# A change to a kernel

A Trainium2 kernel in raw Bass. Each change is traced through the code before it is run; then its result is given, and at the end why.

## The inputs

From the reference program:

~~~python
kernel_name = 'mk_dlrm_tower_d1_rec_r8_782db6'
~~~

The reference program's inputs, by name, type and shape:

~~~text
dense_ctx: float32 [2048, 16]
ids: int32 [2048, 32]
tbl_0: float32 [125000, 64]
tbl_1: float32 [1000, 64]
tbl_2: float32 [1000, 64]
tbl_3: float32 [1250, 64]
tbl_4: float32 [12500, 64]
tbl_5: float32 [1000, 64]
tbl_6: float32 [1250, 64]
tbl_7: float32 [12500, 64]
tbl_8: float32 [1250, 64]
tbl_9: float32 [1000, 64]
tbl_10: float32 [12500, 64]
tbl_11: float32 [1250, 64]
tbl_12: float32 [125000, 64]
tbl_13: float32 [125000, 64]
tbl_14: float32 [12500, 64]
tbl_15: float32 [12500, 64]
tbl_16: float32 [1000, 64]
tbl_17: float32 [12500, 64]
tbl_18: float32 [1000, 64]
tbl_19: float32 [1250, 64]
tbl_20: float32 [1000, 64]
tbl_21: float32 [12500, 64]
tbl_22: float32 [12500, 64]
tbl_23: float32 [1250, 64]
tbl_24: float32 [1000, 64]
tbl_25: float32 [1250, 64]
tbl_26: float32 [1000, 64]
tbl_27: float32 [1000, 64]
tbl_28: float32 [1000, 64]
tbl_29: float32 [1250, 64]
tbl_30: float32 [1000, 64]
tbl_31: float32 [1250, 64]
W_top1: float32 [544, 512]
b_top1: float32 [512]
W_top2: float32 [512, 256]
b_top2: float32 [256]
W_top3: float32 [256, 1]
L0_rec_kernels: float32 [496, 64, 64]
~~~

## The kernel

This version passes the check below.

~~~python
from contextlib import ExitStack
import concourse.bass as bass
from concourse import mybir
B, F, D = 2048, 32, 64
DENSE, H1, H2 = 16, 512, 256
HALVES = 2
HB = B // HALVES
NB = 512
CH = HB // NB
TILES = HB // 128
STAGES = F // 2
START = 1
P = 128
def pair_index(i, j):
    return i * F - i * (i + 1) // 2 + j - i - 1
def make_slots():
    slots = []
    for s in range(F):
        i = F - 1 - s
        slots.append((s, None))
        slots += [(s, m) for m in range(F // 2 - 1, (i + 1) // 2 - 1, -1)]
    return slots
SLOTS = make_slots()
NS = len(SLOTS)
UNITS = [(s, m) for s, m in SLOTS if m is not None]
NU = len(UNITS)
UNIT_OF = {}
SLOT_OF = []
for _k, (_s, _m) in enumerate(SLOTS):
    if _m is not None:
        UNIT_OF[_k] = len(SLOT_OF)
        SLOT_OF.append(_k)
FIRST = [SLOTS.index((s, None)) for s in range(F)]
UNITS_UPTO = [sum(1 for s, _ in UNITS if s <= t) for t in range(F)]
BLOCK = 32
BLOCKS = NS // BLOCK
ZROWS = 2 * NS
ZIN = ZROWS + DENSE
KC = (ZIN + P - 1) // P
KLAST = ZIN - (KC - 1) * P
KB = 4
KBATCH = NU // KB
KLEAD = 2
REDUCES = NS // 2
NEXT = HALVES - 1
assert HALVES == 2
AHEAD = 2
STAGE_AT = {FIRST[2 * a - 1 - (a >= 8) - (a >= 11)]: a for a in range(AHEAD, STAGES)}
assert len(STAGE_AT) == STAGES - AHEAD
NEXT_AT = {226: 0, 242: 1}
SPLIT_AT = [0] + [FIRST[s] + min(2, sum(1 for t, _ in UNITS if t == s)) for s in range(F - 1)]
def z_row(k, t):
    b, kk = divmod(k, BLOCK)
    return b * 2 * BLOCK + (kk % 2) * BLOCK + 2 * (kk // 2) + t
def dlrm_tower(nc, ids, tables, kmat, dense_t, w1, b1, w2, b2, w3, out):
    fp32, fp32r, i32 = mybir.dt.float32, mybir.dt.float32r, mybir.dt.int32
    ALU = mybir.AluOpType
    ACT = mybir.ActivationFunctionType
    z_dram = nc.dram_tensor("z_scratch", (ZROWS, B), fp32).ap()
    ctx = ExitStack()
    with ctx:
        def sb(name, shape, dt=fp32):
            return ctx.enter_context(nc.sbuf_tensor(name, shape, dt))
        def pb(name, shape, dt=fp32):
            return ctx.enter_context(nc.psum_tensor(name, shape, dt))
        def sem(name):
            return ctx.enter_context(nc.semaphore(name))
        x_t = sb("x_t", [P, HALVES, STAGES, HB])
        idx = sb("idx", [P, F * TILES], i32)
        gathered = sb("gathered", [P, 2, TILES, 2, D])
        x_dup = sb("x_dup", [P, 4, HB])
        x_split = sb("x_split", [P, 2, HB], fp32r)
        k_raw = sb("k_raw", [P, 2, KB * P])
        k_high = sb("k_high", [P, 4, KB * P], fp32r)
        k_low = sb("k_low", [P, 4, KB * P], fp32r)
        prod = sb("prod", [P, 4, HB])
        z_out = sb("z_out", [P, 2, NB])
        ident = sb("ident", [P, P])
        sel = sb("sel", [P, 2 * BLOCK - 2])
        b1_sb = sb("b1_sb", [P, H1 // P])
        b2_sb = sb("b2_sb", [P, H2 // P])
        w3_sb = sb("w3_sb", [P, H2 // P])
        room = x_t[:, 0, :, :].rearrange("p a b -> p (a b)")
        at = [0]
        def take(n):
            at[0] += n
            assert at[0] <= STAGES * HB
            return room[:, at[0] - n:at[0]]
        w1_sb = take(KC * H1).rearrange("p (k n) -> p k n", k=KC)
        w2_sb = take(H1 // P * H2).rearrange("p (k n) -> p k n", k=H1 // P)
        z_sb = take(2 * KC * NB).rearrange("p (r k n) -> p r k n", r=2, k=KC)
        h1_sb = take(2 * (H1 // P) * NB).rearrange("p (r k n) -> p r k n", r=2, k=H1 // P)
        h2_sb = take(2 * (H2 // P) * NB).rearrange("p (r k n) -> p r k n", r=2, k=H2 // P)
        y_sb = gathered[0:1, :, :, :, :].rearrange("p a t f d -> p (a t f d)")[:, 0:B]
        m_ps = pb("m_ps", [P, 2, HB])
        acc = pb("acc", [P, 2, NB])
        tr = pb("tr", [P, CH, NB])
        consts_ready = sem("consts_ready")
        zeroed = sem("zeroed")
        sel_zeroed = sem("sel_zeroed")
        idx_loaded = sem("idx_loaded")
        stage_gathered = [sem(f"stage_gathered{r}") for r in range(2)]
        transposed = sem("transposed")
        xt_ready = sem("xt_ready")
        dup_loaded = [sem(f"dup_loaded{r}") for r in range(4)]
        x_high_ready = sem("x_high_ready")
        x_ready = sem("x_ready")
        k_loaded = [sem(f"k_loaded{r}") for r in range(2)]
        k_high_ready = sem("k_high_ready")
        k_ready = sem("k_ready")
        unit_done = sem("unit_done")
        prod_ready = sem("prod_ready")
        reduced = sem("reduced")
        z_ready = sem("z_ready")
        z_stored = [sem(f"z_stored{r}") for r in range(2)]
        small_loaded = sem("small_loaded")
        pool_turn = sem("pool_turn")
        dup_started = sem("dup_started")
        store_started = sem("store_started")
        weights_loaded = sem("weights_loaded")
        z_loaded = [sem(f"z_loaded{r}") for r in range(2)]
        h1_ready = sem("h1_ready")
        h2_ready = sem("h2_ready")
        y_summed = sem("y_summed")
        y_ready = sem("y_ready")
        y_stored = sem("y_stored")
        STAGE_INCS = (STAGES // 2) * 2 * TILES * 16
        MLP = B // NB
        STORES = [len(range(r, BLOCKS, 2)) for r in range(2)]
        h1_summed = sem("h1_summed")
        h2_summed = sem("h2_summed")
        def h1_ps(c, n):
            return m_ps[:, n // 2, (n % 2) * NB:(n % 2 + 1) * NB]
        def h2_ps(c, n):
            return acc[:, n, :]
        def y_ps(c):
            return tr[0:1, c % 2, :]
        block = ctx.enter_context(nc.Block())
        @block.gpsimd
        def _(pool):
            nc.gpsimd.memset(ident[:], 0.0).then_inc(zeroed, 1)
            pool.wait_ge(zeroed, 1)
            nc.gpsimd.affine_select(out=ident[:], in_=ident[:], compare_op=ALU.not_equal, fill=1.0,
                                    base=0, pattern=[[-1, P]], channel_multiplier=1).then_inc(consts_ready, 1)
            def load_ids(h, after):
                for r in range(2) if after else ():
                    pool.wait_ge(stage_gathered[r], h * STAGE_INCS)
                    pool.sem_inc(pool_turn, 1)
                pool.dma_start(idx[:], ids[h, :, :]).then_inc(idx_loaded, 16)
                pool.wait_ge(idx_loaded, 16 * h + 16)
                pool.sem_inc(pool_turn, 1)
            def gather(h, a, first=False):
                if not first:
                    pool.wait_ge(transposed, (h * STAGES + a - 1) * CH + START)
                    pool.sem_inc(pool_turn, 1)
                for t in range(TILES):
                    for f in range(2):
                        field = 2 * (STAGES - 1 - a) + f
                        col = (2 * a + f) * TILES + t
                        nc.gpsimd.indirect_dma_start(
                            out=gathered[:, a % 2, t, f, :], out_offset=None, in_=tables[field],
                            in_offset=bass.IndirectOffsetOnAxis(ap=idx[:, col:col + 1], axis=0),
                        ).then_inc(stage_gathered[a % 2], 16)
            load_ids(0, False)
            for a in range(AHEAD):
                gather(0, a, first=True)
            with pool.Fori(0, HALVES) as h:
                for a in range(AHEAD, STAGES):
                    gather(h, a)
                with pool.If(h < HALVES - 1):
                    load_ids(NEXT, True)
                    for a in range(AHEAD):
                        gather(NEXT, a)
        @block.sync
        def _(sp):
            sp.dma_start(b1_sb[:], b1).then_inc(small_loaded, 16)
            sp.dma_start(b2_sb[:], b2).then_inc(small_loaded, 16)
            sp.dma_start(w3_sb[:], w3).then_inc(small_loaded, 16)
            with sp.Fori(0, HALVES) as h:
                def load_k(kb):
                    sp.wait_ge(k_ready, h * KBATCH + (kb - 1 if kb >= 2 else 0) + START)
                    for half in range(2):
                        sp.dma_start(k_raw[half * D:half * D + D, kb % 2, :],
                                     kmat[:, kb * KB * P:(kb + 1) * KB * P]).then_inc(k_loaded[kb % 2], 16)
                def dup_x(s):
                    i = F - 1 - s
                    sp.wait_ge(x_ready, h * F + (s - 3 if s >= 4 else 0) + START)
                    sp.sem_inc(dup_started, 1)
                    sp.wait_ge(reduced, h * REDUCES + (FIRST[s - 4] // 2 + 1 if s >= 4 else 0) + START)
                    sp.sem_inc(dup_started, 1)
                    sp.wait_ge(xt_ready, h * (CH * STAGES) + CH * (s // 2 + 1) + START)
                    sp.sem_inc(dup_started, 1)
                    lo = (i % 2) * D
                    for half in range(2):
                        sp.dma_start(x_dup[half * D:half * D + D, s % 4, :],
                                     x_t[lo:lo + D, h, s // 2, :]).then_inc(dup_loaded[s % 4], 16)
                def store_z(b):
                    sp.wait_ge(z_ready, h * BLOCKS + b + 1 + START)
                    sp.sem_inc(store_started, 1)
                    for g in range(4):
                        row = b * 2 * BLOCK + (g // 2) * BLOCK
                        sp.dma_start(z_dram[row:row + BLOCK, bass.ds(h * HB + (g % 2) * NB, NB)],
                                     z_out[g * BLOCK:(g + 1) * BLOCK, b % 2, :]).then_inc(z_stored[b % 2], 16)
                for kb in range(KLEAD):
                    load_k(kb)
                for s in range(2 * AHEAD):
                    dup_x(s)
                for k in range(NS):
                    if k in STAGE_AT:
                        dup_x(2 * STAGE_AT[k])
                        dup_x(2 * STAGE_AT[k] + 1)
                    u = UNIT_OF.get(k)
                    if u is not None and u % KB == 0 and u // KB + KLEAD < KBATCH:
                        load_k(u // KB + KLEAD)
                    if k % BLOCK == 8 and k > BLOCK:
                        store_z(k // BLOCK - 1)
                store_z(BLOCKS - 1)
            sp.wait_ge(prod_ready, NU + START)
            sp.dma_start(w1_sb[:, 0:KC - 1, :], w1[0:(KC - 1) * P, :].rearrange("(k p) n -> p k n", p=P)).then_inc(weights_loaded, 16)
            sp.dma_start(w1_sb[0:KLAST, KC - 1, :], w1[(KC - 1) * P:ZIN, :]).then_inc(weights_loaded, 16)
            sp.dma_start(w2_sb, w2.rearrange("(k p) n -> p k n", p=P)).then_inc(weights_loaded, 16)
            for c in range(MLP):
                if c >= 2:
                    sp.wait_ge(h1_summed, (c - 1) * (H1 // P))
                cols = slice(c * NB, (c + 1) * NB)
                if c % CH == 0:
                    h = c // CH
                    for r in range(2):
                        sp.wait_ge(z_stored[r], START + (h + 1) * STORES[r] * 64)
                sp.dma_start(z_sb[:, c % 2, 0:KC - 1, :],
                             z_dram[0:(KC - 1) * P, cols].rearrange("(k p) n -> p k n", p=P)).then_inc(z_loaded[c % 2], 16)
                sp.dma_start(z_sb[0:KLAST - DENSE, c % 2, KC - 1, :], z_dram[(KC - 1) * P:ZROWS, cols]).then_inc(z_loaded[c % 2], 16)
                sp.dma_start(z_sb[KLAST - DENSE:KLAST, c % 2, KC - 1, :], dense_t[:, cols]).then_inc(z_loaded[c % 2], 16)
            sp.wait_ge(y_ready, MLP)
            sp.dma_start(out, y_sb).then_inc(y_stored, 16)
            sp.wait_ge(y_stored, 16)
        @block.scalar
        def _(act):
            for s_ in (xt_ready, x_high_ready, k_high_ready, z_ready, z_stored[0], z_stored[1]):
                act.sem_inc(s_, START)
            def keep_xt(h, a):
                for c in range(CH):
                    act.wait_ge(transposed, (h * STAGES + a) * CH + c + 1 + START)
                    nc.scalar.activation(x_t[:, h, a, c * NB:(c + 1) * NB], tr[:, c, :], ACT.Copy).then_inc(xt_ready, 1)
            for a in range(AHEAD):
                keep_xt(0, a)
            with act.Fori(0, HALVES) as h:
                def split_k(kb):
                    act.wait_ge(k_loaded[kb % 2], h * (32 * KBATCH // 2) + 32 * (kb // 2 + 1))
                    act.wait_ge(unit_done, h * NU + (KB * (kb - 3) if kb >= 4 else 0) + START)
                    nc.scalar.activation(k_high[:, kb % 4, :], k_raw[:, kb % 2, :], ACT.Copy).then_inc(k_high_ready, 1)
                def split_x(s):
                    act.wait_ge(dup_loaded[s % 4], h * (32 * F // 4) + 32 * (s // 4 + 1))
                    act.wait_ge(unit_done, h * NU + (UNITS_UPTO[s - 2] if s >= 2 else 0) + START)
                    act.wait_ge(x_ready, h * F + (s - 1 if s >= 2 else 0) + START)
                    nc.scalar.activation(x_split[:, s % 2, :], x_dup[:, s % 4, :], ACT.Copy).then_inc(x_high_ready, 1)
                def keep_z(b):
                    act.wait_ge(reduced, h * REDUCES + (b + 1) * BLOCK // 2 + START)
                    act.wait_ge(z_stored[b % 2], h * (64 * STORES[b % 2]) + 64 * (b // 2) + START)
                    nc.scalar.activation(z_out[:, b % 2, :], acc[:, b % 2, :], ACT.Copy).then_inc(z_ready, 1)
                for kb in range(KLEAD):
                    split_k(kb)
                for k in range(NS):
                    if k in STAGE_AT:
                        keep_xt(h, STAGE_AT[k])
                    if k in NEXT_AT:
                        with act.If(h < HALVES - 1):
                            keep_xt(NEXT, NEXT_AT[k])
                    u = UNIT_OF.get(k)
                    if u is not None and u % KB == 0 and u // KB + KLEAD < KBATCH:
                        split_k(u // KB + KLEAD)
                    for s in range(F):
                        if SPLIT_AT[s] == k:
                            split_x(s)
                    if k % BLOCK == 4 and k > BLOCK:
                        keep_z(k // BLOCK - 1)
                keep_z(BLOCKS - 1)
            act.wait_ge(small_loaded, 48)
            def keep_h1(c):
                if c >= 2:
                    act.wait_ge(h2_summed, (c - 1) * (H2 // P))
                for n in range(H1 // P):
                    act.wait_ge(h1_summed, c * (H1 // P) + n + 1)
                    last = nc.scalar.activation(h1_sb[:, c % 2, n, :], h1_ps(c, n), ACT.Relu,
                                                bias=b1_sb[:, n:n + 1])
                    last.then_inc(h1_ready, 1)
            def keep_h2(c):
                if c >= 2:
                    act.wait_ge(y_summed, c - 1)
                for n in range(H2 // P):
                    act.wait_ge(h2_summed, c * (H2 // P) + n + 1)
                    nc.scalar.activation(h2_sb[:, c % 2, n, :], h2_ps(c, n), ACT.Relu,
                                         bias=b2_sb[:, n:n + 1]).then_inc(h2_ready, 1)
            keep_h1(0)
            for c in range(MLP):
                if c + 1 < MLP:
                    keep_h1(c + 1)
                keep_h2(c)
        @block.vector
        def _(dve):
            for s_ in (x_ready, k_ready, prod_ready):
                dve.sem_inc(s_, START)
            nc.vector.memset(sel[:], 0.0).then_inc(sel_zeroed, 1)
            dve.wait_ge(sel_zeroed, 1)
            nc.vector.memset(sel[0:D, BLOCK - 2:BLOCK - 1], 1.0).then_inc(consts_ready, 1)
            nc.vector.memset(sel[D:P, BLOCK - 1:BLOCK], 1.0).then_inc(consts_ready, 1)
            with dve.Fori(0, HALVES) as h:
                def split_k(kb):
                    dve.wait_ge(k_high_ready, h * KBATCH + kb + 1 + START)
                    nc.vector.tensor_tensor(k_low[:, kb % 4, :], k_raw[:, kb % 2, :],
                                            k_high[:, kb % 4, :].bitcast(fp32), ALU.subtract).then_inc(k_ready, 1)
                def split_x(s):
                    dve.wait_ge(x_high_ready, h * F + s + 1 + START)
                    nc.vector.tensor_tensor(x_split[D:P, s % 2, :], x_dup[D:P, s % 4, :],
                                            x_split[D:P, s % 2, :].bitcast(fp32), ALU.subtract).then_inc(x_ready, 1)
                for kb in range(KLEAD):
                    split_k(kb)
                for k in range(NS):
                    u = UNIT_OF.get(k)
                    if u is not None:
                        m = SLOTS[k][1]
                        dve.wait_ge(unit_done, h * NU + u + 1 + START)
                        dve.wait_ge(reduced, h * REDUCES + (SLOT_OF[u - 4] // 2 + 1 if u >= 4 else 0) + START)
                        nc.vector.tensor_tensor(prod[:, u % 4, :], m_ps[:, u % 2, :],
                                                x_t[:, h, STAGES - 1 - m, :], ALU.mult).then_inc(prod_ready, 1)
                        if u % KB == 0 and u // KB + KLEAD < KBATCH:
                            split_k(u // KB + KLEAD)
                    for s in range(F):
                        if SPLIT_AT[s] == k:
                            split_x(s)
            for c in range(MLP):
                dve.wait_ge(y_summed, c + 1)
                nc.vector.tensor_copy(y_sb[0:1, c * NB:(c + 1) * NB], y_ps(c)).then_inc(y_ready, 1)
        @block.tensor
        def _(pe):
            for s_ in (transposed, unit_done, reduced):
                pe.sem_inc(s_, START)
            pe.wait_ge(consts_ready, 3)
            def transpose(h, a, first=False):
                pe.wait_ge(stage_gathered[a % 2], h * STAGE_INCS + (a // 2 + 1) * 2 * TILES * 16)
                for c in range(CH):
                    if not first:
                        pe.wait_ge(xt_ready, (h * STAGES + a - 1) * CH + c + 1 + START)
                    for t in range(NB // P):
                        last = nc.tensor.transpose(
                            tr[:, c, t * P:(t + 1) * P],
                            gathered[:, a % 2, c * (NB // P) + t, :, :].rearrange("p f d -> p (f d)"), ident[:])
                    last.then_inc(transposed, 1)
            for a in range(AHEAD):
                transpose(0, a, first=(a == 0))
            with pe.Fori(0, HALVES) as h:
                def multiply(k):
                    u, s = UNIT_OF[k], SLOTS[k][0]
                    if u % KB == 0:
                        pe.wait_ge(k_ready, h * KBATCH + u // KB + 1 + START)
                    if u == 0 or SLOTS[SLOT_OF[u - 1]][0] != s:
                        pe.wait_ge(x_ready, h * F + s + 1 + START)
                    pe.wait_ge(prod_ready, h * NU + (u - 1 if u >= 2 else 0) + START)
                    cols = slice((u % KB) * P, (u % KB + 1) * P)
                    for part, k_part in enumerate((k_high, k_low)):
                        for c in range(CH):
                            last = nc.tensor.matmul(m_ps[:, u % 2, c * NB:(c + 1) * NB], k_part[:, u // KB % 4, cols],
                                                    x_split[:, s % 2, c * NB:(c + 1) * NB],
                                                    start=(part == 0), stop=(part == 1))
                    last.then_inc(unit_done, 1)
                def reduce(t):
                    b, q = divmod(t, BLOCK // 2)
                    if q == 0:
                        pe.wait_ge(z_ready, h * BLOCKS + (b - 1 if b >= 2 else 0) + START)
                    for k in (2 * t, 2 * t + 1):
                        s, m = SLOTS[k]
                        if m is None:
                            pe.wait_ge(dup_loaded[s % 4], h * (32 * F // 4) + 32 * (s // 4 + 1))
                            data = x_dup[:, s % 4, :]
                        else:
                            pe.wait_ge(prod_ready, h * NU + UNIT_OF[k] + 1 + START)
                            data = prod[:, UNIT_OF[k] % 4, :]
                        for c in range(CH):
                            g = (k % 2) * 2 + c
                            last = nc.tensor.matmul(acc[g * BLOCK:(g + 1) * BLOCK, b % 2, :],
                                                    sel[:, BLOCK - 2 - 2 * q:2 * BLOCK - 2 - 2 * q],
                                                    data[:, c * NB:(c + 1) * NB],
                                                    start=(q == 0), stop=(q == BLOCK // 2 - 1))
                    last.then_inc(reduced, 1)
                for k in range(NS):
                    if k in STAGE_AT:
                        transpose(h, STAGE_AT[k])
                    if k in NEXT_AT:
                        with pe.If(h < HALVES - 1):
                            transpose(NEXT, NEXT_AT[k])
                    if k in UNIT_OF:
                        multiply(k)
                    if k % 2 == 1 and k > 1:
                        reduce(k // 2 - 1)
                reduce(REDUCES - 1)
            pe.wait_ge(weights_loaded, 48)
            pe.wait_ge(small_loaded, 48)
            pe.wait_ge(prod_ready, HALVES * NU + START)
            pe.wait_ge(z_ready, HALVES * BLOCKS + START)
            pe.wait_ge(xt_ready, HALVES * CH * STAGES + START)
            def layer1(c):
                pe.wait_ge(z_loaded[c % 2], 48 * (c // 2 + 1))
                for n in range(H1 // P):
                    if c:
                        pe.wait_ge(h1_ready, (c - 1) * (H1 // P) + n + 1)
                    for kc in range(KC):
                        rows = P if kc < KC - 1 else KLAST
                        last = nc.tensor.matmul(h1_ps(c, n), w1_sb[0:rows, kc, n * P:(n + 1) * P],
                                                z_sb[0:rows, c % 2, kc, :], start=(kc == 0), stop=(kc == KC - 1))
                    last.then_inc(h1_summed, 1)
            def layer2(c):
                pe.wait_ge(h1_ready, (c + 1) * (H1 // P))
                for n in range(H2 // P):
                    if c:
                        pe.wait_ge(h2_ready, (c - 1) * (H2 // P) + n + 1)
                    for kc in range(H1 // P):
                        last = nc.tensor.matmul(h2_ps(c, n), w2_sb[:, kc, n * P:(n + 1) * P],
                                                h1_sb[:, c % 2, kc, :], start=(kc == 0), stop=(kc == H1 // P - 1))
                    last.then_inc(h2_summed, 1)
            def layer3(c):
                pe.wait_ge(h2_ready, (c + 1) * (H2 // P))
                if c >= 2:
                    pe.wait_ge(y_ready, c - 1)
                for kc in range(H2 // P):
                    last = nc.tensor.matmul(y_ps(c), w3_sb[:, kc:kc + 1], h2_sb[:, c % 2, kc, :],
                                            start=(kc == 0), stop=(kc == H2 // P - 1))
                last.then_inc(y_summed, 1)
            layer1(0)
            for c in range(MLP):
                if c + 1 < MLP:
                    layer1(c + 1)
                layer2(c)
                layer3(c)
def kernel(**inputs):
    import numpy as np
    import concourse.bacc as bacc
    from concourse.bass_utils import run_bass_kernel_spmd
    ids = np.asarray(inputs["ids"])
    k_in = np.asarray(inputs["L0_rec_kernels"])
    w1_in = np.asarray(inputs["W_top1"])
    ids_l = ids.reshape(HALVES, TILES, P, STAGES, 2)[:, :, :, ::-1, :].transpose(0, 2, 3, 4, 1)
    k_l = np.zeros((D, NU, 2, D), k_in.dtype)
    w1_l = np.zeros((ZIN, H1), w1_in.dtype)
    for k, (s, m) in enumerate(SLOTS):
        i = F - 1 - s
        if m is None:
            w1_l[z_row(k, 0)] = w1_in[i]
            continue
        for t in range(2):
            if 2 * m + t > i:
                p = pair_index(i, 2 * m + t)
                k_l[:, UNIT_OF[k], t, :] = k_in[p]
                w1_l[z_row(k, t)] = w1_in[F + p]
    w1_l[ZROWS:] = w1_in[w1_in.shape[0] - DENSE:]
    arrays = {
        "ids": np.ascontiguousarray(ids_l).reshape(HALVES, P, F * TILES),
        "kmat": k_l.reshape(D, NU * P),
        "dense_t": np.ascontiguousarray(np.asarray(inputs["dense_ctx"]).T),
        "w1": w1_l,
        "b1": np.ascontiguousarray(np.asarray(inputs["b_top1"]).reshape(H1 // P, P).T),
        "w2": np.ascontiguousarray(inputs["W_top2"]),
        "b2": np.ascontiguousarray(np.asarray(inputs["b_top2"]).reshape(H2 // P, P).T),
        "w3": np.ascontiguousarray(np.asarray(inputs["W_top3"]).reshape(H2 // P, P).T),
    }
    for f in range(F):
        arrays[f"tbl_{f}"] = np.ascontiguousarray(inputs[f"tbl_{f}"])
    nc = bacc.Bacc("TRN2", target_bir_lowering=False, num_devices=1)
    aps = {name: nc.dram_tensor(f"in_{name}", a.shape, mybir.dt.from_np(a.dtype), kind="ExternalInput").ap()
           for name, a in arrays.items()}
    out = nc.dram_tensor("out_y", (1, B), mybir.dt.float32, kind="ExternalOutput").ap()
    dlrm_tower(nc, aps["ids"], [aps[f"tbl_{f}"] for f in range(F)], aps["kmat"], aps["dense_t"],
               aps["w1"], aps["b1"], aps["w2"], aps["b2"], aps["w3"], out)
    r = run_bass_kernel_spmd(nc, [{f"in_{n}": a for n, a in arrays.items()}], core_ids=[0])
    return np.asarray(r.results[0]["out_y"]).reshape(B, 1)
~~~

## The check

Each version is built for the chip and then run in the instruction-level simulator with its race detector on. The run must end, and the outputs must be finite and agree with the reference within bounds. A version can fail by a data race, a semaphore race, a deadlock, NaN or inf, wrong values, a read of memory that it has not written, or a refusal by the build. The simulator fills memory that was never written with NaN and refuses most reads of bytes that still belong to an earlier tile.

## Change 1, to the kernel above

~~~diff
--- before.py
+++ after.py
@@ -10,6 +10,7 @@
 TILES = HB // 128
 STAGES = F // 2
 START = 1
+MR = 3
 P = 128
 def pair_index(i, j):
     return i * F - i * (i + 1) // 2 + j - i - 1
@@ -48,7 +49,6 @@
 STAGE_AT = {FIRST[2 * a - 1 - (a >= 8) - (a >= 11)]: a for a in range(AHEAD, STAGES)}
 assert len(STAGE_AT) == STAGES - AHEAD
 NEXT_AT = {226: 0, 242: 1}
-SPLIT_AT = [0] + [FIRST[s] + min(2, sum(1 for t, _ in UNITS if t == s)) for s in range(F - 1)]
 def z_row(k, t):
     b, kk = divmod(k, BLOCK)
     return b * 2 * BLOCK + (kk % 2) * BLOCK + 2 * (kk // 2) + t
@@ -68,8 +68,9 @@
         x_t = sb("x_t", [P, HALVES, STAGES, HB])
         idx = sb("idx", [P, F * TILES], i32)
         gathered = sb("gathered", [P, 2, TILES, 2, D])
-        x_dup = sb("x_dup", [P, 4, HB])
-        x_split = sb("x_split", [P, 2, HB], fp32r)
+        x_high = sb("x_high", [P, HB], fp32r)
+        x_low = sb("x_low", [P, HB], fp32r)
+        x_split = sb("x_split", [P, 4, HB], fp32r)
         k_raw = sb("k_raw", [P, 2, KB * P])
         k_high = sb("k_high", [P, 4, KB * P], fp32r)
         k_low = sb("k_low", [P, 4, KB * P], fp32r)
@@ -92,9 +93,9 @@
         h1_sb = take(2 * (H1 // P) * NB).rearrange("p (r k n) -> p r k n", r=2, k=H1 // P)
         h2_sb = take(2 * (H2 // P) * NB).rearrange("p (r k n) -> p r k n", r=2, k=H2 // P)
         y_sb = gathered[0:1, :, :, :, :].rearrange("p a t f d -> p (a t f d)")[:, 0:B]
-        m_ps = pb("m_ps", [P, 2, HB])
-        acc = pb("acc", [P, 2, NB])
-        tr = pb("tr", [P, CH, NB])
+        m_ps = pb("m_ps", [P, MR, HB])
+        acc = pb("acc", [P, NB])
+        tr = pb("tr", [P, NB])
         consts_ready = sem("consts_ready")
         zeroed = sem("zeroed")
         sel_zeroed = sem("sel_zeroed")
@@ -102,7 +103,7 @@
         stage_gathered = [sem(f"stage_gathered{r}") for r in range(2)]
         transposed = sem("transposed")
         xt_ready = sem("xt_ready")
-        dup_loaded = [sem(f"dup_loaded{r}") for r in range(4)]
+        split_loaded = [sem(f"split_loaded{r}") for r in range(4)]
         x_high_ready = sem("x_high_ready")
         x_ready = sem("x_ready")
         k_loaded = [sem(f"k_loaded{r}") for r in range(2)]
@@ -115,8 +116,8 @@
         z_stored = [sem(f"z_stored{r}") for r in range(2)]
         small_loaded = sem("small_loaded")
         pool_turn = sem("pool_turn")
-        dup_started = sem("dup_started")
-        store_started = sem("store_started")
+        sp_turn = sem("sp_turn")
+        act_turn = sem("act_turn")
         weights_loaded = sem("weights_loaded")
         z_loaded = [sem(f"z_loaded{r}") for r in range(2)]
         h1_ready = sem("h1_ready")
@@ -132,9 +133,9 @@
         def h1_ps(c, n):
             return m_ps[:, n // 2, (n % 2) * NB:(n % 2 + 1) * NB]
         def h2_ps(c, n):
-            return acc[:, n, :]
+            return m_ps[:, 2, n * NB:(n + 1) * NB]
         def y_ps(c):
-            return tr[0:1, c % 2, :]
+            return tr[0:1, :]
         block = ctx.enter_context(nc.Block())
         @block.gpsimd
         def _(pool):
@@ -182,21 +183,20 @@
                     for half in range(2):
                         sp.dma_start(k_raw[half * D:half * D + D, kb % 2, :],
                                      kmat[:, kb * KB * P:(kb + 1) * KB * P]).then_inc(k_loaded[kb % 2], 16)
-                def dup_x(s):
-                    i = F - 1 - s
-                    sp.wait_ge(x_ready, h * F + (s - 3 if s >= 4 else 0) + START)
-                    sp.sem_inc(dup_started, 1)
+                def stack_x(s):
+                    i, a = F - 1 - s, s // 2
+                    sp.wait_ge(unit_done, h * NU + (UNITS_UPTO[s - 4] if s >= 4 else 0) + START)
+                    sp.sem_inc(sp_turn, 1)
                     sp.wait_ge(reduced, h * REDUCES + (FIRST[s - 4] // 2 + 1 if s >= 4 else 0) + START)
-                    sp.sem_inc(dup_started, 1)
-                    sp.wait_ge(xt_ready, h * (CH * STAGES) + CH * (s // 2 + 1) + START)
-                    sp.sem_inc(dup_started, 1)
+                    sp.sem_inc(sp_turn, 1)
+                    sp.wait_ge(x_ready, h * STAGES + a + 1 + START)
+                    sp.sem_inc(sp_turn, 1)
                     lo = (i % 2) * D
-                    for half in range(2):
-                        sp.dma_start(x_dup[half * D:half * D + D, s % 4, :],
-                                     x_t[lo:lo + D, h, s // 2, :]).then_inc(dup_loaded[s % 4], 16)
+                    sp.dma_start(x_split[0:D, s % 4, :].bitcast(fp32), x_high[lo:lo + D, :].bitcast(fp32)).then_inc(split_loaded[s % 4], 16)
+                    sp.dma_start(x_split[D:P, s % 4, :].bitcast(fp32), x_low[lo:lo + D, :].bitcast(fp32)).then_inc(split_loaded[s % 4], 16)
                 def store_z(b):
                     sp.wait_ge(z_ready, h * BLOCKS + b + 1 + START)
-                    sp.sem_inc(store_started, 1)
+                    sp.sem_inc(sp_turn, 1)
                     for g in range(4):
                         row = b * 2 * BLOCK + (g // 2) * BLOCK
                         sp.dma_start(z_dram[row:row + BLOCK, bass.ds(h * HB + (g % 2) * NB, NB)],
@@ -204,15 +204,15 @@
                 for kb in range(KLEAD):
                     load_k(kb)
                 for s in range(2 * AHEAD):
-                    dup_x(s)
+                    stack_x(s)
                 for k in range(NS):
                     if k in STAGE_AT:
-                        dup_x(2 * STAGE_AT[k])
-                        dup_x(2 * STAGE_AT[k] + 1)
+                        stack_x(2 * STAGE_AT[k])
+                        stack_x(2 * STAGE_AT[k] + 1)
                     u = UNIT_OF.get(k)
                     if u is not None and u % KB == 0 and u // KB + KLEAD < KBATCH:
                         load_k(u // KB + KLEAD)
-                    if k % BLOCK == 8 and k > BLOCK:
+                    if k % BLOCK == 6 and k > BLOCK:
                         store_z(k // BLOCK - 1)
                 store_z(BLOCKS - 1)
             sp.wait_ge(prod_ready, NU + START)
@@ -236,12 +236,14 @@
             sp.wait_ge(y_stored, 16)
         @block.scalar
         def _(act):
-            for s_ in (xt_ready, x_high_ready, k_high_ready, z_ready, z_stored[0], z_stored[1]):
+            for s_ in (xt_ready, x_high_ready, k_high_ready, z_ready, z_stored[0], z_stored[1],
+                       *split_loaded):
                 act.sem_inc(s_, START)
             def keep_xt(h, a):
                 for c in range(CH):
                     act.wait_ge(transposed, (h * STAGES + a) * CH + c + 1 + START)
-                    nc.scalar.activation(x_t[:, h, a, c * NB:(c + 1) * NB], tr[:, c, :], ACT.Copy).then_inc(xt_ready, 1)
+                    act.sem_inc(act_turn, 1)
+                    nc.scalar.activation(x_t[:, h, a, c * NB:(c + 1) * NB], tr[:], ACT.Copy).then_inc(xt_ready, 1)
             for a in range(AHEAD):
                 keep_xt(0, a)
             with act.Fori(0, HALVES) as h:
@@ -249,30 +251,31 @@
                     act.wait_ge(k_loaded[kb % 2], h * (32 * KBATCH // 2) + 32 * (kb // 2 + 1))
                     act.wait_ge(unit_done, h * NU + (KB * (kb - 3) if kb >= 4 else 0) + START)
                     nc.scalar.activation(k_high[:, kb % 4, :], k_raw[:, kb % 2, :], ACT.Copy).then_inc(k_high_ready, 1)
-                def split_x(s):
-                    act.wait_ge(dup_loaded[s % 4], h * (32 * F // 4) + 32 * (s // 4 + 1))
-                    act.wait_ge(unit_done, h * NU + (UNITS_UPTO[s - 2] if s >= 2 else 0) + START)
-                    act.wait_ge(x_ready, h * F + (s - 1 if s >= 2 else 0) + START)
-                    nc.scalar.activation(x_split[:, s % 2, :], x_dup[:, s % 4, :], ACT.Copy).then_inc(x_high_ready, 1)
+                def split_x(a):
+                    for s in (2 * a - 2, 2 * a - 1):
+                        act.wait_ge(split_loaded[s % 4], h * (32 * F // 4) + (32 * (s // 4 + 1) if a else 0) + START)
+                    act.wait_ge(xt_ready, (h * STAGES + a + 1) * CH + START)
+                    act.sem_inc(act_turn, 1)
+                    nc.scalar.activation(x_high[:], x_t[:, h, a, :], ACT.Copy).then_inc(x_high_ready, 1)
                 def keep_z(b):
                     act.wait_ge(reduced, h * REDUCES + (b + 1) * BLOCK // 2 + START)
                     act.wait_ge(z_stored[b % 2], h * (64 * STORES[b % 2]) + 64 * (b // 2) + START)
-                    nc.scalar.activation(z_out[:, b % 2, :], acc[:, b % 2, :], ACT.Copy).then_inc(z_ready, 1)
+                    nc.scalar.activation(z_out[:, b % 2, :], acc[:], ACT.Copy).then_inc(z_ready, 1)
+                split_x(0)
                 for kb in range(KLEAD):
                     split_k(kb)
+                split_x(1)
                 for k in range(NS):
                     if k in STAGE_AT:
                         keep_xt(h, STAGE_AT[k])
+                        split_x(STAGE_AT[k])
                     if k in NEXT_AT:
                         with act.If(h < HALVES - 1):
                             keep_xt(NEXT, NEXT_AT[k])
                     u = UNIT_OF.get(k)
                     if u is not None and u % KB == 0 and u // KB + KLEAD < KBATCH:
                         split_k(u // KB + KLEAD)
-                    for s in range(F):
-                        if SPLIT_AT[s] == k:
-                            split_x(s)
-                    if k % BLOCK == 4 and k > BLOCK:
+                    if k % BLOCK == 3 and k > BLOCK:
                         keep_z(k // BLOCK - 1)
                 keep_z(BLOCKS - 1)
             act.wait_ge(small_loaded, 48)
@@ -309,25 +312,26 @@
                     dve.wait_ge(k_high_ready, h * KBATCH + kb + 1 + START)
                     nc.vector.tensor_tensor(k_low[:, kb % 4, :], k_raw[:, kb % 2, :],
                                             k_high[:, kb % 4, :].bitcast(fp32), ALU.subtract).then_inc(k_ready, 1)
-                def split_x(s):
-                    dve.wait_ge(x_high_ready, h * F + s + 1 + START)
-                    nc.vector.tensor_tensor(x_split[D:P, s % 2, :], x_dup[D:P, s % 4, :],
-                                            x_split[D:P, s % 2, :].bitcast(fp32), ALU.subtract).then_inc(x_ready, 1)
+                def split_x(a):
+                    dve.wait_ge(x_high_ready, h * STAGES + a + 1 + START)
+                    nc.vector.tensor_tensor(x_low[:], x_t[:, h, a, :],
+                                            x_high[:].bitcast(fp32), ALU.subtract).then_inc(x_ready, 1)
+                split_x(0)
                 for kb in range(KLEAD):
                     split_k(kb)
+                split_x(1)
                 for k in range(NS):
                     u = UNIT_OF.get(k)
                     if u is not None:
                         m = SLOTS[k][1]
                         dve.wait_ge(unit_done, h * NU + u + 1 + START)
                         dve.wait_ge(reduced, h * REDUCES + (SLOT_OF[u - 4] // 2 + 1 if u >= 4 else 0) + START)
-                        nc.vector.tensor_tensor(prod[:, u % 4, :], m_ps[:, u % 2, :],
+                        nc.vector.tensor_tensor(prod[:, u % 4, :], m_ps[:, u % MR, :],
                                                 x_t[:, h, STAGES - 1 - m, :], ALU.mult).then_inc(prod_ready, 1)
                         if u % KB == 0 and u // KB + KLEAD < KBATCH:
                             split_k(u // KB + KLEAD)
-                    for s in range(F):
-                        if SPLIT_AT[s] == k:
-                            split_x(s)
+                    if k in STAGE_AT:
+                        split_x(STAGE_AT[k])
             for c in range(MLP):
                 dve.wait_ge(y_summed, c + 1)
                 nc.vector.tensor_copy(y_sb[0:1, c * NB:(c + 1) * NB], y_ps(c)).then_inc(y_ready, 1)
@@ -339,11 +343,11 @@
             def transpose(h, a, first=False):
                 pe.wait_ge(stage_gathered[a % 2], h * STAGE_INCS + (a // 2 + 1) * 2 * TILES * 16)
                 for c in range(CH):
-                    if not first:
-                        pe.wait_ge(xt_ready, (h * STAGES + a - 1) * CH + c + 1 + START)
+                    if not (first and c == 0):
+                        pe.wait_ge(xt_ready, (h * STAGES + a) * CH + c + START)
                     for t in range(NB // P):
                         last = nc.tensor.transpose(
-                            tr[:, c, t * P:(t + 1) * P],
+                            tr[:, t * P:(t + 1) * P],
                             gathered[:, a % 2, c * (NB // P) + t, :, :].rearrange("p f d -> p (f d)"), ident[:])
                     last.then_inc(transposed, 1)
             for a in range(AHEAD):
@@ -354,30 +358,30 @@
                     if u % KB == 0:
                         pe.wait_ge(k_ready, h * KBATCH + u // KB + 1 + START)
                     if u == 0 or SLOTS[SLOT_OF[u - 1]][0] != s:
-                        pe.wait_ge(x_ready, h * F + s + 1 + START)
-                    pe.wait_ge(prod_ready, h * NU + (u - 1 if u >= 2 else 0) + START)
+                        pe.wait_ge(split_loaded[s % 4], h * (32 * F // 4) + 32 * (s // 4 + 1) + START)
+                    pe.wait_ge(prod_ready, h * NU + (u - MR + 1 if u >= MR else 0) + START)
                     cols = slice((u % KB) * P, (u % KB + 1) * P)
                     for part, k_part in enumerate((k_high, k_low)):
                         for c in range(CH):
-                            last = nc.tensor.matmul(m_ps[:, u % 2, c * NB:(c + 1) * NB], k_part[:, u // KB % 4, cols],
-                                                    x_split[:, s % 2, c * NB:(c + 1) * NB],
+                            last = nc.tensor.matmul(m_ps[:, u % MR, c * NB:(c + 1) * NB], k_part[:, u // KB % 4, cols],
+                                                    x_split[:, s % 4, c * NB:(c + 1) * NB],
                                                     start=(part == 0), stop=(part == 1))
                     last.then_inc(unit_done, 1)
                 def reduce(t):
                     b, q = divmod(t, BLOCK // 2)
                     if q == 0:
-                        pe.wait_ge(z_ready, h * BLOCKS + (b - 1 if b >= 2 else 0) + START)
+                        pe.wait_ge(z_ready, h * BLOCKS + b + START)
                     for k in (2 * t, 2 * t + 1):
                         s, m = SLOTS[k]
                         if m is None:
-                            pe.wait_ge(dup_loaded[s % 4], h * (32 * F // 4) + 32 * (s // 4 + 1))
-                            data = x_dup[:, s % 4, :]
+                            pe.wait_ge(split_loaded[s % 4], h * (32 * F // 4) + 32 * (s // 4 + 1) + START)
+                            data = x_split[:, s % 4, :].bitcast(fp32)
                         else:
                             pe.wait_ge(prod_ready, h * NU + UNIT_OF[k] + 1 + START)
                             data = prod[:, UNIT_OF[k] % 4, :]
                         for c in range(CH):
                             g = (k % 2) * 2 + c
-                            last = nc.tensor.matmul(acc[g * BLOCK:(g + 1) * BLOCK, b % 2, :],
+                            last = nc.tensor.matmul(acc[g * BLOCK:(g + 1) * BLOCK, :],
                                                     sel[:, BLOCK - 2 - 2 * q:2 * BLOCK - 2 - 2 * q],
                                                     data[:, c * NB:(c + 1) * NB],
                                                     start=(q == 0), stop=(q == BLOCK // 2 - 1))
@@ -419,8 +423,8 @@
                     last.then_inc(h2_summed, 1)
             def layer3(c):
                 pe.wait_ge(h2_ready, (c + 1) * (H2 // P))
-                if c >= 2:
-                    pe.wait_ge(y_ready, c - 1)
+                if c >= 1:
+                    pe.wait_ge(y_ready, c)
                 for kc in range(H2 // P):
                     last = nc.tensor.matmul(y_ps(c), w3_sb[:, kc:kc + 1], h2_sb[:, c % 2, kc, :],
                                             start=(kc == 0), stop=(kc == H2 // P - 1))
@@ -444,7 +448,7 @@
     for k, (s, m) in enumerate(SLOTS):
         i = F - 1 - s
         if m is None:
-            w1_l[z_row(k, 0)] = w1_in[i]
+            w1_l[z_row(k, 0)] = w1_l[z_row(k, 1)] = w1_in[i]
             continue
         for t in range(2):
             if 2 * m + t > i:
~~~

### Trace

1. Hunks in order.
- `MR = 3` is added and `SPLIT_AT` is removed.
- `x_dup` [P,4,HB] and `x_split` [P,2,HB] become `x_high`, `x_low` [P,HB] and `x_split` [P,4,HB].
- `m_ps` has 3 slots, `acc` one bank, `tr` one bank.
- `split_loaded` replaces `dup_loaded`; `sp_turn` and `act_turn` replace the started semaphores.
- `h2_ps` moves to `m_ps` slot 2; `y_ps` uses the single `tr` bank.
- SP: `dup_x` becomes `stack_x`, with a `unit_done` wait; `store_z` moves to `k % BLOCK == 6`.
- ACT: START goes to `split_loaded`; `split_x(a)` works per stage; `keep_z` moves to `k % BLOCK == 3`.
- DVE: `split_x(a)` writes `x_low`; products read `m_ps[:, u % MR, :]`.
- PE: waits in transpose, multiply, reduce and layer3 change. Host: `w1_l` fills both rows of a pass-through slot.

2. Space. PSUM: `m_ps` 3 × 4 KiB = 6 banks, `acc` 1, `tr` 1, so 8 banks, and the Trainium skill gives 8 per partition. SBUF: 16 + 8 KiB removed and 4 + 4 + 16 KiB added, so the total is unchanged.

3. Numbers needed later. Field s has 16 - (32-s)//2 = (s+1)//2 units. Then `UNITS_UPTO[t]` = floor((t+1)²/4) and `FIRST[s]` = s + floor(s²/4). NU = 256, NS = 288, KBATCH = 64, REDUCES = 144, BLOCKS = 9. `STAGE_AT` keys for a = 2..15 are 5, 11, 19, 29, 41, 55, 63, 80, 99, 109, 131, 155, 181, 209.

4. Values. Do the stacked halves still add up? Field s = 2a is i = 31-2a, odd, lo = 64; s = 2a+1 has lo = 0. `x_split` holds high in 0:64 and low in 64:128, and both k parts multiply both halves. A pass-through reduction gives sum(high) in row 2q and sum(low) in row 2q+1. `w1_l[z_row(k, 0)] = w1_l[z_row(k, 1)] = w1_in[i]` adds them again.

5. Operand types. Both DMAs bitcast source and destination to fp32, so neither casts on an SP queue. The reduction bitcasts `x_split` to fp32 against fp32 `sel`. Whether a builder objects to fp32r bytes arriving by DMA, the Trainium skill does not say; the printed lines show nothing against it.

6. Single `x_high`/`x_low`. Could stage a overwrite data still being copied? ACT `split_x(a)` waits on `split_loaded` for s = 2a-2 and 2a-1, at 32*(s//4+1)+1, which is all 32 increments of each field's two DMAs. For h = 1, a = 0, it waits for 257 on slots 2 and 3: eight uses of 32 plus START. DVE's write of `x_low` follows through `x_high_ready`. Those copies were issued after `x_ready`, so DVE's read of `x_high` is over too. No overwrite remains.

7. START on `split_loaded` comes from ACT before its first `x_high_ready`; SP's first copy follows DVE's `x_ready`, hence follows START. The increments are ordered.

8. One `tr` bank. PE waits `xt_ready >= (h*16+a)*2+c+1`, which is the copy of the previous chunk. ACT copies c = 0 while PE waits for c = 1. For a = 2: 5, then 6; reached after stage 1 and after stage 2's first chunk. This alternates correctly.

9. One `acc` bank. `reduce(16b)` runs at PE k = 32b+3 and waits `z_ready >= b+1`. `keep_z(b-1)` needs `reduce(16b-1)`, run at k = 32b+1, and ACT calls it at k = 32b+3. At k = 99 and 131 ACT first does `keep_xt` and `split_x`, whose transpose PE issues at the start of the same k. No cycle there.

10. Next the added wait in `stack_x(s)`: `unit_done >= h*NU + UNITS_UPTO[s-4] + 1`. SP is one in-order stream that also issues `load_k`. Can the wait need a K batch that SP has not issued?
First trip, a = 2 at k = 5: `stack_x(5)` needs `UNITS_UPTO[1]` = 1 unit; batches 0 and 1 are loaded, and batch 2 went at k = 2. Satisfied.
a = 8 at k = 63: `stack_x(17)` needs units through field 13, all at k ≤ 62. Satisfied.
a = 10 at k = 99: units through 17, all before 99. Satisfied.

11. From a = 11 the call comes before the awaited units. k = 109 = `FIRST[19]`; `stack_x(23)` needs `UNITS_UPTO[19]` = 100, that is u = 0..99. Units before k = 109 are u ≤ 89; u = 88 issued `load_k(24)`, covering u = 96..99. Just enough, so this trip passes with no batch to spare.

12. a = 12: index 2*12-1-1-1 = 21, k = 131 = 21 + 110. `stack_x(24)` needs 110 units; these precede k = 131. `stack_x(25)` needs `UNITS_UPTO[21]` = floor(484/4) = 121, that is u = 0..120, semaphore value 122 for h = 0. Field 21 has 11 units, u = 110..120 at k = 132..142.

13. Which batches has SP issued by then? The last unit with u % 4 == 0 before k = 131 is u = 108, which issued `load_k(29)`, covering u = 116..119. Unit 120 is in batch 30. `load_k(30)` is called at u = 112, k = 134, after `stack_x(25)` in SP's stream.

14. Does anything let u = 120 run without it? `multiply` has `if u % KB == 0: pe.wait_ge(k_ready, ... u // KB + 1 + START)`, here 32. `k_ready` reaches 32 only after DVE `split_k(30)`, which waits `k_high_ready` from ACT `split_k(30)`, which waits `k_loaded[0] >= 32*16`. Only `load_k(30)` supplies its last 32. SP stands at `unit_done >= 122`, while `unit_done` can reach 121. The cycle SP → PE → DVE → ACT → SP closes. The old `dup_x(25)` waited for `x_ready` and for `reduced` at `FIRST[21]//2+1` = 66, reached at k = 133 without unit 120; it had no `unit_done` wait.

15. Remaining places. `prod_ready` with `u - MR + 1` frees slot u-3 correctly. `h2_ps` in slot 2 comes after PE waits for all products. layer3 with `y_ready >= c` protects the one `tr` bank. `y_ready` starts at 0 and increments once per c.

16. Weighing: no earlier race, uninitialised read or space fault was found. The cycle at k = 131, h = 0 depends only on program order and counts, so it should stop every schedule. The expected failure is a hang with SP in `stack_x(25)` and PE before unit 120.

Verdict before the run: it deadlocks (chance of passing: 3 in 100).

### Result

The version deadlocked.

~~~text
DeadlockException: Deadlock detected!
simulate(): machine quiescent with 14 timeline(s) still parked — deadlock:
  Core 0: ACT waits for SP, SP waits for PE, PE waits for DVE, DVE waits for ACT.
  The program has branches, so an instruction said to be still to come may never run.
  Core 0: ACT is stuck at I-2618 (RegisterAlu, just before kernel.py:253): k_loaded1 (Sem115) is 384 and must be >= 416. SP I-1078 (DMACopy, kernel.py:184) adds 16 on each pass of its loop, and SP is stuck in that loop at I-1562; 63 more instructions would add to it.
  Core 0: SP is stuck at I-1562 (EventSemaphore, just after kernel.py:196): unit_done (Sem118) is 97 and must be >= 101. PE I-5146 (Matmult, kernel.py:366) adds 1 on each pass of its loop, and PE is stuck in that loop at I-6459; 255 more instructions would add to it.
  Core 0: PE is stuck at I-6459 (Matmult, kernel.py:384): prod_ready (Sem119) is 94 and must be >= 95. DVE I-3142 (TensorTensor, kernel.py:329) adds 1 on each pass of its loop, and DVE is stuck in that loop at I-3904; 255 more instructions would add to it.
  Core 0: DVE is stuck at I-3904 (TensorTensor, kernel.py:313): k_high_ready (Sem116) is 26 and must be >= 27. ACT I-2099 (Activation, kernel.py:253) adds 1 on each pass of its loop, and ACT is stuck in that loop at I-261
~~~

## Trying a fix

SP holds at `unit_done` 97 of 101: 101 is `UNITS_UPTO[19]` + `START`, so this is `stack_x(23)` at k = 109, which step 11 passed. ACT lacks batch 25 (`k_loaded1` 384 of 416). Its `load_k(25)` stands at u = 92, k = 112, behind SP's wait. DVE calls `split_k(25)` right after product 92 (`k_high_ready` 26 of 27), so `prod_ready` stays 94 and PE's `reduce(56)`, needing product 93, waits for 95. Unit 95 was PE's last. The DVE line is cut at its end. The added `unit_done` wait set it off. It protects `x_split` and must stay; the call must instead follow every awaited unit. `(a >= 11)` in `STAGE_AT` puts stages 11 to 15 at `FIRST[2a-3]`, before field 2a-3's units; `FIRST[2a-2]` follows them in every engine's stream.

~~~diff
--- before.py
+++ after.py
@@ -47,5 +47,5 @@
 assert HALVES == 2
 AHEAD = 2
-STAGE_AT = {FIRST[2 * a - 1 - (a >= 8) - (a >= 11)]: a for a in range(AHEAD, STAGES)}
+STAGE_AT = {FIRST[2 * a - 1 - (a >= 8)]: a for a in range(AHEAD, STAGES)}
 assert len(STAGE_AT) == STAGES - AHEAD
 NEXT_AT = {226: 0, 242: 1}
~~~

Stages 11 to 15 move to k = 120, 143, 168, 195 and 224. Every unit awaited by `stack_x(2a+1)` then precedes the call, with its K loads and DVE splits. Field 2a still starts later, and 224 stays before `NEXT_AT`'s 226. At k = 195 `keep_z(5)` follows the stage work, but its reduction ended at k = 193, as with k = 99 before. All 14 keys stay distinct. The remaining risk is a race or value fault late in the run that the hang hid. Chance of passing: 87 in 100.

The patched version passed the check.

The run bears out the cause and shows the fault cured in all five stages; the patched version was not run on a chip. No wait was loosened. The patch adds more order than needed: the transposes, copies and splits of stages 11 to 15 also move 11 to 15 slots later, though only `stack_x(2a + 1)` had to move. The section above also asks too much of that call when it says that it must follow every awaited unit: it must follow only the loads that those units and the products before them need, which for stage 11 means `load_k(25)` at k = 112. That gives up some run-ahead of these stages. No other place shows the slip.

## Why change 1 failed

An in-order stream may wait for a unit only after issuing every load that the unit's producers need first; the code's counts give this rule. The passing kernel's `dup_x(23)` had no `unit_done` wait. Its `reduced` wait needed reductions of slots up to 109, which PE finishes at k = 111 after unit 91, with the batches already loaded. The Trainium skill's page on debugging hangs lists unsatisfiable semaphore waits as a cause, so a chip would likely hang too; not run.

The trace in hindsight. Right ring and right wait, but the wrong place. Steps 10 and 14 decided it: step 10 asked the right question, and step 14 named the right ring of engines, though PE waits in it on `prod_ready` and not on `k_ready`.

Step 11, "this trip passes with no batch to spare", is false: batch 24 suffices for the matmuls of units 96..99, but not for the products that they and the reductions wait for.

Step 14, "`unit_done` can reach 121", is false by the same block: were k = 131 reached, `split_k(30)` after product 112 would hold it at 117 (not run).

Step 16, "The cycle at k = 131" and "SP in `stack_x(25)` and PE before unit 120", is false: the stop comes at k = 109, with PE in `reduce(56)` after unit 95.

Step 5's doubt about fp32r bytes arriving by DMA is settled for the build and simulator by the patched version's pass.

To carry over. When a wait is added to an in-order stream that also issues look-ahead loads, compare the awaited unit with the loads issued before that point. Count the consumers' own look-ahead too: here DVE needed batch u//4 + 2 before its next product, not just the batch the matmul reads.
